# A change to a kernel

A Trainium2 kernel in raw Bass. Each change is traced through the code before it is run; then its result is given, and at the end why.

## The inputs

The reference program's inputs, by name, type and shape:

~~~text
x: float32 [6250, 64]
src: int32 [206250]
dst: int32 [206250]
edge_attr_16: float32 [206250, 16]
edge_attr_32: float32 [206250, 32]
L0_gnn_W1: float32 [80, 64]
L0_gnn_b1: float32 [64]
L0_gnn_Wres: float32 [64, 64]
L0_gnn_bres: float32 [64]
L1_gnn_Wq0: float32 [64, 64]
L1_gnn_bq0: float32 [64]
L1_gnn_Wk0: float32 [64, 64]
L1_gnn_bk0: float32 [64]
L1_gnn_Wv0: float32 [64, 64]
L1_gnn_bv0: float32 [64]
L1_gnn_We0: float32 [32, 64]
L1_gnn_Ws0: float32 [64, 64]
L1_gnn_bs0: float32 [64]
L1_gnn_Wq1: float32 [64, 64]
L1_gnn_bq1: float32 [64]
L1_gnn_Wk1: float32 [64, 64]
L1_gnn_bk1: float32 [64]
L1_gnn_Wv1: float32 [64, 64]
L1_gnn_bv1: float32 [64]
L1_gnn_We1: float32 [32, 64]
L1_gnn_Ws1: float32 [64, 64]
L1_gnn_bs1: float32 [64]
L1_gnn_Wq2: float32 [64, 64]
L1_gnn_bq2: float32 [64]
L1_gnn_Wk2: float32 [64, 64]
L1_gnn_bk2: float32 [64]
L1_gnn_Wv2: float32 [64, 64]
L1_gnn_bv2: float32 [64]
L1_gnn_We2: float32 [32, 64]
L1_gnn_Ws2: float32 [64, 64]
L1_gnn_bs2: float32 [64]
L1_gnn_prelu_a: float32 []
~~~

## The kernel

This version passes the check below. Parts that the changes do not touch are left out, as marked.

~~~python
import numpy as np
from contextlib import ExitStack
import concourse.bass as bass
from concourse import mybir
F32 = mybir.dt.float32
I32 = mybir.dt.int32
BF16 = mybir.dt.bfloat16
ALU = mybir.AluOpType
ACT = mybir.ActivationFunctionType
AX = mybir.AxisListType
BIG = 1.0e30
EPS = 1e-5
T = 8
BE = 128 * T
BIAS = 6
W = 64
class Sizes:
    def __init__(self, n, e):
        self.n = n
        self.e = e
        self.blocks = -(-e // BE)
        self.blocks += self.blocks % 2
        self.tiles = -(-(n + 1 + W) // 128)
        self.nc = self.tiles * 128
        self.idle = n + 1
        self.peel = (self.blocks - 3) % 3
        self.smax = W + self.blocks + -(-(n + 1) // W) + 3 + 3
        assert self.idle + W <= self.nc and self.smax <= 512
class At:
    def __init__(self, i, c):
        self.i, self.c = i, c
    def __add__(self, d):
        return At(self.i, self.c + d)
    def __sub__(self, d):
        return At(self.i, self.c - d)
    @property
    def slot(self):
        return self.c % 3
    def times(self, k, add):
        return self.i * k + (self.c // 3 * k + add)
    def value(self):
        return self.i * 3 + self.c
def gnn_program(nc, z, a):
    ctx = ExitStack()
    with ctx:
        build(nc, z, a, ctx)
def build(nc, z, a, ctx):
    B, NCOL, NT, SM = z.blocks, z.nc, z.tiles, z.smax
    N = z.n
    def sb(name, shape, dt=F32):
        return ctx.enter_context(nc.sbuf_tensor(name, shape, dt))
    def pb(name, shape, dt=F32):
        return ctx.enter_context(nc.psum_tensor(name, shape, dt))
    def sem(name):
        return ctx.enter_context(nc.semaphore(name))
    XR = sb("XR", [128, NT, 64])
    WK = sb("WK", [128, NT, 64])
    hT = sb("hT", [65, NCOL])
    acc = sb("acc", [66, NCOL])
    SQ = sb("SQ", [128, NT, 64])
# ... lines 61 to 70 left out
    cmb = sb("cmb", [128, W], BF16)
    idb = sb("idb", [128, 128], BF16)
    sel = sb("sel", [66, 2, 64])
    e0 = sb("e0", [64, 1])
# ... lines 75 to 92 left out
    G = [sb(f"G{u}", [128, T, 128]) for u in range(3)]
    sdn = [sb(f"sdn{u}", [128, 3 * T], I32) for u in range(3)]
    ea = [sb(f"ea{u}", [128, 256]) for u in range(3)]
    dr = [sb(f"dr{u}", [16, 128], I32) for u in range(3)]
    qw = [sb(f"qw{u}", [W, 192], BF16) for u in range(3)]
    O = [sb(f"O{u}", [128, T, W]) for u in range(3)]
    Ob = [sb(f"Ob{u}", [128, T, W], BF16) for u in range(3)]
    OTs = [sb(f"OTs{u}", [W, T, 128], BF16) for u in range(3)]
    kj = sb("kj", [128, T, 64])
    vj = [sb(f"vj{u}", [128, T, 64]) for u in range(3)]
    vals = [sb(f"vals{u}", [128, T, 66]) for u in range(3)]
    al = [sb(f"al{u}", [128, 2 * T]) for u in range(3)]
    tb = [sb(f"tb{u}", [16, 128]) for u in range(3)]
    flg = [sb(f"flg{u}", [16, 128]) for u in range(3)]
    Fs = sb("Fs", [16, 128])
    fw = [sb(f"fw{u}", [128, T, 8], BF16) for u in range(3)]
    cont = [sb(f"cont{u}", [128, 1]) for u in range(3)]
    cr = sb("cr", [128, 8], BF16)
    fm = sb("fm", [128, T, 2])
    pbm = sb("pbm", [W, T + 1])
    X = sb("X", [W, 2, T + 1])
    Mm = sb("Mm", [W, 2])
    Mb = sb("Mb", [W, 8], BF16)
    X1 = sb("X1", [W, 2, T + 1])
    d1 = sb("d1", [128, T, 2])
    df = sb("df", [W, 2])
    fb = sb("fb", [W, 66])
    dd = sb("dd", [128, T, 2])
    pE = [pb(f"pE{u}", [128, T * 64]) for u in range(3)]
    pOT = pb("pOT", [W, T * 128], BF16)
    pY = pb("pY", [128, 512])
    pQ = pb("pQ", [128, 512])
    pS = pb("pS", [128, 512])
    pG = pb("pG", [128, 512])
    pAT = pS[0:16, 0:128]
    pFb = pS[:, 128:144]
    pMn = pS[0:W, 160:160 + 5 * (T + 1)]
    pMe = pS[:, 256:256 + 5 * T]
    pFac = pG[0:66, 64:65]
    def dram(name, shape, dt=F32):
        return nc.dram_tensor(name, shape, dt, kind="Internal").ap()
    PT = dram("PT", [NCOL, 192], BF16)
    KV = [dram(f"KV{l}", [NCOL, 128]) for l in range(3)]
    QT = [dram(f"QT{l}", [NCOL, 192], BF16) for l in range(3)]
    queue = {k: [] for k in "VAPGS"}
    done = {k: sem(f"done_{k}") for k in "VAPG"}
    count = dict.fromkeys("VAPG", 0)
    def op(k, f, *waits):
        count[k] += 1
        def run(e):
            for s, v in waits:
                e.wait_ge(s, v)
            f(e).then_inc(done[k], 1)
        queue[k].append(run)
        return done[k], count[k]
    def dma(k, s, n, f, *waits):
        def run(e):
            for q, v in waits:
                e.wait_ge(q, v)
            f(e).then_inc(s, 16)
        queue[k].append(run)
        return s, n
    def last(k):
        return done[k], count[k]
    s_w = sem("s_w")
    nw = [0]
    def load(out, src, k="S"):
        nw[0] += 16
        dma(k, s_w, nw[0], lambda e, out=out, src=src: e.dma_start(out, src))
    def row(v, m):
        return v.rearrange("(a m) -> a m", a=1) if m else v
    s_x = sem("s_x")
    s_fl = sem("s_fl")
# ... lines 166 to 207 left out
    op("V", lambda e: e.tensor_copy(cmb[:, :], cmat[:, :]), g_t)
    op("V", lambda e: e.tensor_copy(idb[:, :], ident[:, :]), g_t)
    io_t = op("V", lambda e: e.tensor_copy(iof[:, :], ioi[:, :]), g_t)
    op("V", lambda e: e.tensor_copy(flf[:, :, :], fl[:, :, :]), fl_t)
    v = op("V", lambda e: e.tensor_tensor(wi[:, 0, :], fl[:, 1, :], fl[:, 0, :], ALU.subtract))
    v = op("V", lambda e: e.tensor_scalar(wi[:, 1, :], wi[:, 0, :], 6, None, ALU.arith_shift_right), v)
    v = op("V", lambda e: e.memset(pe_[:, :, :], 0.0), v)
    v = op("V", lambda e: e.memset(pe_[:, 3, :], 1.0), v)
    v = op("V", lambda e: e.tensor_copy(pe_[:, 0, 0:B], wi[:, 1, :]), v)
    v = op("V", lambda e: e.tensor_scalar(pe_[:, 0, 0:B], pe_[:, 0, 0:B], 1.0, None, ALU.add), v)
    v = op("V", lambda e: e.tensor_tensor_scan(pe_[:, 1, 1:B + 1], pe_[:, 3, 0:B], pe_[:, 0, 0:B], 0.0,
                                               ALU.mult, ALU.add), v)
    v = op("V", lambda e: e.scalar_tensor_tensor(pe_[:, 2, 0:B], pe_[:, 1, 0:B], -float(W), flf[:, 0, :],
                                                 ALU.mult, ALU.add), v)
    v = op("V", lambda e: e.tensor_tensor(pe_[:, 0, 0:B - 1], pe_[:, 2, 1:B], pe_[:, 2, 0:B - 1], ALU.subtract), v)
    v = op("V", lambda e: e.memset(pe_[:, 0, B - 1:B], 0.0), v)
    HB = B // 2
    for k in range(2):
        op("P", lambda e, k=k: e.matmul(pQ[0:HB, k:k + 1], pe_[:, 1, 1 + k:B + 1:2], ones[0:1, 0:1],
                                        start=True, stop=True), v, g_t)
        op("P", lambda e, k=k: e.matmul(pQ[0:HB, 2 + k:3 + k], pe_[:, 0, k:B:2], ones[0:1, 0:1],
                                        start=True, stop=True))
    p = op("P", lambda e: e.matmul(pQ[:, 4:5], ones[0:1, :], flf[:, 0, 0:1], start=True, stop=True))
    v = op("V", lambda e: e.tensor_copy(pcol[0:HB, :, :], pQ[0:HB, 0:4].rearrange("p (a b) -> p a b", a=2)), p)
    f0 = sb("f0", [128, 1])
    op("V", lambda e: e.tensor_copy(f0[:, :], pQ[:, 4:5]))
    for k in range(2):
        op("V", lambda e, k=k: e.tensor_scalar(cmp_[0:HB, k, :], iof[0:HB, :], pcol[0:HB, 0, k:k + 1], None,
                                               ALU.is_ge), v)
        v2 = op("V", lambda e, k=k: e.tensor_scalar(dlh[0:HB, k, :], ones[0:HB, :], pcol[0:HB, 1, k:k + 1], None,
                                                    ALU.mult))
    for k in range(2):
        op("P", lambda e, k=k: e.matmul(pS[:, 0:SM], ones[0:HB, :], cmp_[0:HB, k, :],
                                        start=k == 0, stop=k == 1), v2)
    for k in range(2):
        p = op("P", lambda e, k=k: e.matmul(pG[:, 0:SM], dlh[0:HB, k, :], cmp_[0:HB, k, :],
                                            start=k == 0, stop=k == 1))
    idle = float(z.idle)
    v = op("V", lambda e: e.scalar_tensor_tensor(bf[:, :], iof[:, :], float(W), pG[:, 0:SM], ALU.mult, ALU.add), p)
    v = op("V", lambda e: e.tensor_scalar(bf[:, :], bf[:, :], f0[:, 0:1], idle, ALU.add, ALU.min), v)
    v3 = op("V", lambda e: e.tensor_scalar(cmp_[:, 0, :], pS[:, 0:SM], float(B), idle, ALU.is_ge, ALU.mult), v)
    v = op("V", lambda e: e.tensor_tensor(bf[:, :], bf[:, :], cmp_[:, 0, :], ALU.max), v3)
    op("V", lambda e: e.tensor_copy(tbl[:, 1, :], bf[:, :]), v)
    op("V", lambda e: e.tensor_scalar(tbl[:, 0, :], pS[:, 0:SM], float(B - 1), None, ALU.min))
    v = op("V", lambda e: e.tensor_scalar(n3[:, 0, :], iof[0:1, :], 3.0, 4.0 + z.peel, ALU.mult, ALU.add))
    v = op("V", lambda e: e.tensor_scalar(n3[:, 0, :], n3[:, 0, :], pe_[:, 1, B:B + 1], None, ALU.is_le), v)
    v = op("V", lambda e: e.tensor_reduce(n3[:, 1, 0:1], n3[:, 0, :], AX.X, ALU.add), v)
    t_t = op("V", lambda e: e.tensor_copy(ntr[0:1, :], n3[:, 1, 0:1]), v)
    op("V", lambda e: e.memset(hT[64:65, :], 1.0))
    op("V", lambda e: e.memset(pMe, 0.0))
    op("V", lambda e: e.memset(acc[:, :], 0.0))
    for u in range(3):
        op("V", lambda e, u=u: e.memset(flg[u][:, :], 0.0))
        op("V", lambda e, u=u: e.memset(vals[u][:, :, 64:66], 1.0))
    def norm_rows(xt):
        bank = [pQ, pY]
        v = op("V", lambda e: e.tensor_reduce(st[:, 0, :], XR[:, :, :], AX.X, ALU.add), xt)
        v = op("V", lambda e: e.tensor_scalar(st[:, 0, :], st[:, 0, :], 1.0 / 64, None, ALU.mult), v)
        v = op("V", lambda e: e.tensor_tensor(WK[:, :, :], XR[:, :, :], st[:, 0, :].unsqueeze(2).to_broadcast(
            [128, NT, 64]), ALU.subtract), v)
        sq = SQ[:, :, :]
        v = op("V", lambda e: e.tensor_tensor(sq, WK[:, :, :], WK[:, :, :], ALU.mult), v)
        v = op("V", lambda e: e.tensor_reduce(st[:, 1, :], sq, AX.X, ALU.add), v)
        v = op("V", lambda e: e.tensor_scalar(st[:, 1, :], st[:, 1, :], 1.0 / 64, EPS, ALU.mult, ALU.add), v)
        s = op("A", lambda e: e.activation(st[:, 2, :], st[:, 1, :], ACT.Sqrt), v)
        v = op("V", lambda e: e.reciprocal(st[:, 3, :], st[:, 2, :]), s)
        v = op("V", lambda e: e.tensor_tensor(WK[:, :, :], WK[:, :, :], st[:, 3, :].unsqueeze(2).to_broadcast(
            [128, NT, 64]), ALU.mult), v)
        evs = []
        for c in range(-(-NT // 4)):
            m = min(4, NT - 4 * c)
            for j in range(m):
                w = [v, g_t] if c < 2 else [evs[c - 2]]
                pt = op("P", lambda e, c=c, j=j: e.transpose(bank[c % 2][0:64, 128 * j:128 * j + 128],
                                                             WK[:, 4 * c + j, :], ident[:, :]), *w)
            evs.append(op("A", lambda e, c=c, m=m: e.activation(
                hT[0:64, 512 * c:512 * c + 128 * m], bank[c % 2][0:64, 0:128 * m], ACT.Relu), pt))
        return evs
    s_t = [sem(f"s_t{l}") for l in range(2)]
    nt = [0, 0]
    def tables(evs, lhs_n, weights, kv, qt):
        bank = [pE[0], pE[1]]
        free, qs = [], []
        nt0 = nt[0]
        for c in range(-(-NT // 2)):
            m = min(2, NT - 2 * c)
            g = (c // 2) % 2
            for j in range(m):
                w = [evs[c // 2]] + ([free[c - 2]] if c >= 2 else [w_t])
                pt = op("P", lambda e, c=c, j=j: e.matmul(
                    bank[c % 2][:, lhs_n * j:lhs_n * j + lhs_n], hT[:, 256 * c + 128 * j:256 * c + 128 * j + 128],
                    weights, start=True, stop=True), *w)
            w = [pt] + ([(s_t[g], nt[g])] if c % 2 == 0 and nt[g] else [])
            if c % 2 == 0 and len(qs) > 1:
                w.append(qs[-2])
            ev = op("A", lambda e, c=c, m=m, g=g: e.activation(
                stg[:, g, 2 * (c % 2):2 * (c % 2) + m, 0:lhs_n],
                bank[c % 2][:, 0:lhs_n * m].rearrange("p (t c) -> p t c", t=m), ACT.Copy), *w)
            free.append(ev)
            if c % 2 == 1 or 2 * c + m >= NT:
                t0, tn = 4 * (c // 2), min(4, NT - 4 * (c // 2))
                if kv is not None:
                    nt[g] += 16
                    dma("S", s_t[g], nt[g], lambda e, t0=t0, tn=tn, g=g: e.dma_start(
                        kv[128 * t0:128 * (t0 + tn), :].rearrange("(t p) c -> p t c", p=128),
                        stg[:, g, 0:tn, 0:128]), ev)
                src = stg[:, g, 0:tn, lhs_n - 64:lhs_n]
                hi, mi, lo = (stq[:, g, 0:tn, 64 * k:64 * k + 64] for k in range(3))
                rr = rq[:, 0:tn, :]
                w = [ev] + ([(s_t[g], nt[g] - 16 * (kv is not None))] if c > 3 or nt0 else [])
                v = op("V", lambda e, a=hi, b=src: e.tensor_copy(a, b), *w)
                v = op("V", lambda e, a=rr, b=src, c_=hi: e.tensor_tensor(a, b, c_, ALU.subtract), v)
                v = op("V", lambda e, a=mi, b=rr: e.tensor_copy(a, b), v)
                v = op("V", lambda e, a=lo, b=rr, c_=mi: e.tensor_tensor(a, b, c_, ALU.subtract), v)
                qs.append(v)
                nt[g] += 16
                dma("S", s_t[g], nt[g], lambda e, t0=t0, tn=tn, g=g: e.dma_start(
                    qt[128 * t0:128 * (t0 + tn), :].rearrange("(t p) c -> p t c", p=128),
                    stq[:, g, 0:tn, :]), v)
        return [(s_t[0], nt[0]), (s_t[1], nt[1])]
    def fold(kind, l, rows):
        bank = [pQ, pY]
        bank2 = [pS, pG]
        vt = op("V", lambda e: e.memset(pbm[:, :], 0.0))
        evs = []
        lhs = wr[:, :] if kind == "mean" else wskip[:, l, :]
        for c in range(-(-NCOL // 512)):
            n = min(512, NCOL - 512 * c)
            sl = slice(512 * c, 512 * c + n)
            wc = slice(0, n)
            buf = fbuf[:, 0, 0:n]
            buf2 = fbuf[:, 1, 0:n]
            w = [w_t, vt] if c < 2 else [evs[c - 2]]
            pt = op("P", lambda e, c=c, sl=sl, n=n: e.matmul(bank[c % 2][0:64, 0:n], lhs, hT[:, sl],
                                                             start=True, stop=True), *w)
            pd = op("P", lambda e, c=c, sl=sl, n=n: e.matmul(bank2[c % 2][0:64, 0:n], sel[0:rows, rows - 65, :],
                                                             acc[0:rows, sl], start=True, stop=True))
            v = last("V")
            if kind == "mean":
                v = op("V", lambda e, c=c, n=n, buf=buf: e.tensor_scalar(buf, bank2[c % 2][0:64, 0:n], 1.0, None,
                                                                         ALU.max), vt, v, pd)
            else:
                v = op("V", lambda e, c=c, n=n, buf=buf: e.tensor_scalar(buf, bank2[c % 2][0:64, 0:n], 1e-16, None,
                                                                         ALU.add), vt, v, pd)
            v = op("V", lambda e, buf=buf: e.reciprocal(buf, buf), v)
            v = op("V", lambda e, buf=buf, sl=sl: e.tensor_tensor(buf, acc[0:64, sl], buf, ALU.mult), v)
            v = op("V", lambda e, buf=buf, c=c, n=n: e.tensor_tensor(buf, buf, bank[c % 2][0:64, 0:n], ALU.add), v, pt)
            if kind == "mean":
                v = op("V", lambda e, buf=buf, sl=sl: e.tensor_scalar(hT[0:64, sl], buf, 0.0, None, ALU.max), v)
            elif kind == "mid":
                v = op("V", lambda e, buf=buf, buf2=buf2: e.tensor_scalar(buf2, buf, 0.0, pra[:, 0:1], ALU.min,
                                                                         ALU.mult), v)
                v = op("V", lambda e, buf=buf, buf2=buf2, sl=sl: e.scalar_tensor_tensor(
                    hT[0:64, sl], buf, 0.0, buf2, ALU.max, ALU.add), v)
            else:
                v = op("V", lambda e, buf=buf, sl=sl: e.tensor_copy(hT[0:64, sl], buf), v)
            op("V", lambda e, sl=sl: e.memset(acc[:, sl], 0.0))
            evs.append(v)
        return evs
    def add_rows(evs):
        bank = [pE[0], pE[1]]
        out = []
        for c in range(-(-NT // 8)):
            m = min(8, NT - 8 * c)
            for j in range(m):
                t = 8 * c + j
                w = [evs[t // 4]] + ([out[c - 2]] if c >= 2 else [])
                pt = op("P", lambda e, c=c, j=j, t=t: e.transpose(bank[c % 2][:, 64 * j:64 * j + 64],
                                                                  hT[0:64, 128 * t:128 * t + 128],
                                                                  ident[0:64, 0:64]), *w)
            out.append(op("V", lambda e, c=c, m=m: e.tensor_tensor(
                XR[:, 8 * c:8 * c + m, :], XR[:, 8 * c:8 * c + m, :],
                bank[c % 2][:, 0:64 * m].rearrange("p (t c) -> p t c", t=m), ALU.add), pt))
        return out
    spare = sem("spare")
    def edge_pass(name, kind, l, heads, start, qtab, kvtab, eat, ready):
        H, C = heads, 64 // heads
        scale = 1.0 / float(np.sqrt(np.float32(C)))
        att = kind == "att"
        AR = 64 + H
        if att:
            order = {
                "V": ["B scan", "A cont", "A last", "B fm", "B fhi", "B flo", "B cr", "A kj", "B pbm",
                      "B X1", "B X", "B Mm", "B Mhi", "B Mlo", "B df", "A vj", "B d1", "B d", "A prod",
                      "B vals", "A alpha", "A flag", "C facc", "C acc", "Z O"],
                "P": ["B Fb"] + [f"A OT{m}" for m in range(T)] + [f"B Mn{j}" for j in range(T + 1)]
                     + ["C fac"] + [f"C agg{j}" for j in range(5)] + [f"B Me{j}" for j in range(T)]
                     + [f"C agg{j}" for j in range(5, T)] + [f"A q{j}" for j in range(3 * T)]
                     + ["Z e0", "Z e1", "A aT"],
                "A": ["A tb", "A OTs", "B fb", "B fbw", "B w", "Z Ob"],
            }
        else:
            order = {
                "V": ["Z O", "C acc"],
                "P": ["A e0"] + [f"A q{j}" for j in range(3 * T)] + [f"Z OT{m}" for m in range(T)]
                     + [f"B agg{j}" for j in range(T)],
                "A": ["Z Ob", "A relu", "Z OTs"],
            }
        lead = {"Z": 2, "A": 1, "B": 0, "C": -1}
        prog = {k: sem(f"{name}_{k}") for k in "VPA"}
        s_i = [sem(f"{name}_i{u}") for u in range(3)]
        s_l = [sem(f"{name}_l{u}") for u in range(3)]
        s_g = [sem(f"{name}_g{u}") for u in range(3)]
        stage = {k: {o[2:]: o[0] for o in order[k]} for k in order}
        pos = {k: {o[2:]: n for n, o in enumerate(order[k])} for k in order}
        K = {k: len(order[k]) for k in order}
        NL = 4 if att else 2
        def val(k, o, s):
            t4 = s + (BIAS - lead[stage[k][o]])
            return t4.times(3 * K[k], 0) + (t4.c % 3) * K[k] + pos[k][o] + 1
        def after(e, k, o, s):
            e.wait_ge(prog[k], val(k, o, s))
        def hold(e):
            e.sem_inc(spare, 1)
        def ge16(e, sems, per, s):
            e.wait_ge(sems[s.slot], s.times(16 * per, 16 * per))
        def v_O(e, s):
            u = s.slot
            ge16(e, s_i, 1, s)
            after(e, "P", "agg7", s - 3)
            return e.scalar_tensor_tensor(
                O[u][:, :, :], sdn[u][:, T:2 * T].unsqueeze(2).to_broadcast([128, T, W]),
                bf[:, bass.ds(s.value(), 1)],
                iof[:, 0:W].unsqueeze(1).to_broadcast([128, T, W]), ALU.subtract, ALU.is_equal)
        def v_last(e, s):
            u = s.slot
            after(e, "P", f"Mn{T}", s - 3)
            return e.tensor_tensor(fw[u][:, :, 2 * H:2 * H + 1], sdn[u][:, T:2 * T].unsqueeze(2),
                                   sdn[u][:, 2 * T:3 * T].unsqueeze(2), ALU.not_equal)
        def v_cont(e, s):
            u, before = s.slot, (s - 1).slot
            if isinstance(s.i, int) and s.i == 0 and s.c == 0:
                return e.memset(cont[u][:, :], 0.0)
            return e.tensor_scalar(cont[u][:, :], sdn[before][:, 2 * T - 1:2 * T],
                                   bf[:, bass.ds(s.value(), 1)], None, ALU.is_equal)
        def v_kj(e, s):
            u = s.slot
            ge16(e, s_g, T, s)
            after(e, "P", "e1", s)
            after(e, "V", "alpha", s - 1)
            return e.tensor_tensor(kj[:, :, :], G[u][:, :, 0:64],
                                   pE[u][:, :].rearrange("p (j c) -> p j c", c=64), ALU.add)
        def v_vj(e, s):
            u = s.slot
            return e.tensor_tensor(vj[u][:, :, :], G[u][:, :, 64:128],
                                   pE[u][:, :].rearrange("p (j c) -> p j c", c=64), ALU.add)
        def v_prod(e, s):
            after(e, "V", "kj", s)
            after(e, "P", "q23", s)
            return e.tensor_tensor(kj[:, :, :], kj[:, :, :], pQ[:, :].rearrange("p (j c) -> p j c", c=64), ALU.mult)
        def v_alpha(e, s):
            u = s.slot
            after(e, "V", "prod", s)
            return e.tensor_reduce(al[u][:, 0:H * T].rearrange("p (h j) -> p j h", h=H),
                                   kj[:, :, :].rearrange("p j (h c) -> p j h c", h=H), AX.X, ALU.add)
        def v_flag(e, s):
            u = s.slot
            after(e, "A", "tb", s)
            return e.tensor_tensor(flg[u][0:H * T, 1:128], tb[u][0:H * T, 0:127], tb[u][0:H * T, 1:128],
                                   ALU.subtract)
        def v_scan(e, s):
            u = s.slot
            after(e, "V", "flag", s)
            after(e, "P", "aT", s)
            return e.tensor_tensor_scan(Fs[0:H * T, :], flg[u][0:H * T, :], pAT[0:H * T, :], -BIG, ALU.add, ALU.max)
        def v_fm(e, s):
            u = s.slot
            after(e, "P", "Fb", s)
            after(e, "V", "last", s)
            return e.tensor_tensor(fm[:, :, 0:H], pFb[:, 0:H * T].rearrange("p (h j) -> p j h", h=H),
                                   fw[u][:, :, 2 * H:2 * H + 1].to_broadcast([128, T, H]), ALU.mult)
        def v_fhi(e, s):
            after(e, "V", "fm", s)
            return e.tensor_copy(fw[s.slot][:, :, 0:H], fm[:, :, 0:H])
        def v_flo(e, s):
            u = s.slot
            after(e, "V", "fhi", s)
            return e.tensor_tensor(fw[u][:, :, H:2 * H], fm[:, :, 0:H], fw[u][:, :, 0:H], ALU.subtract)
        NM = 2 * H + 1
        pmn = pMn[:, 0:(T + 1) * NM].rearrange("p (j h) -> p j h", h=NM)
        pme = pMe[:, 0:T * NM].rearrange("p (j h) -> p j h", h=NM)
        def v_cr(e, s):
            u = s.slot
            after(e, "V", "cont", s)
            return e.tensor_scalar(cr[:, 0:NM], pme[:, T - 1, :], cont[u][:, 0:1], None, ALU.mult)
        def v_pbm(e, s):
            after(e, "P", f"Mn{T}", s)
            return e.tensor_scalar(pbm[:, :], pmn[:, :, 2 * H], -1.0, BIG, ALU.add, ALU.mult)
        def v_X1(e, s):
            after(e, "V", "pbm", s)
            return e.tensor_tensor(X1[:, 0:H, :], pmn[:, :, 0:H].rearrange("p j h -> p h j"),
                                   pbm[:, :].unsqueeze(1).to_broadcast([W, H, T + 1]), ALU.add)
        def v_X(e, s):
            after(e, "V", "X1", s)
            return e.tensor_tensor(X[:, 0:H, :], pmn[:, :, H:2 * H].rearrange("p j h -> p h j"),
                                   X1[:, 0:H, :], ALU.add)
        def v_Mm(e, s):
            after(e, "V", "X", s)
            return e.tensor_reduce(Mm[:, 0:H], X[:, 0:H, :], AX.X, ALU.max)
        def v_Mhi(e, s):
            after(e, "V", "Mm", s)
            return e.tensor_copy(Mb[:, 0:H], Mm[:, 0:H])
        def v_Mlo(e, s):
            after(e, "V", "Mhi", s)
            return e.tensor_tensor(Mb[:, H:2 * H], Mm[:, 0:H], Mb[:, 0:H], ALU.subtract)
        def v_df(e, s):
            after(e, "A", "fbw", s - 1)
            return e.tensor_tensor(df[:, 0:H], X[:, 0:H, T], Mm[:, 0:H], ALU.subtract)
        def v_d1(e, s):
            u = s.slot
            after(e, "P", f"Me{T - 1}", s)
            return e.tensor_tensor(d1[:, :, 0:H], al[u][:, 0:H * T].rearrange("p (h j) -> p j h", h=H),
                                   pme[:, :, 0:H], ALU.subtract)
        def v_d(e, s):
            after(e, "V", "d1", s)
            return e.tensor_tensor(dd[:, :, 0:H], d1[:, :, 0:H], pme[:, :, H:2 * H], ALU.subtract)
        def v_vals(e, s):
            u = s.slot
            after(e, "A", "w", s)
            after(e, "V", "vj", s)
            return e.tensor_tensor(
                vals[u][:, :, 0:64].rearrange("p j (h c) -> p j h c", h=H),
                vj[u][:, :, :].rearrange("p j (h c) -> p j h c", h=H),
                vals[u][:, :, 64:64 + H].unsqueeze(3).to_broadcast([128, T, H, C]), ALU.mult)
        base_of = {}
        def v_facc(e, s):
            base_of[s.c] = e.value_load(tbl[0:1, 1, bass.ds(s.value(), 1)], min_val=0, max_val=z.idle)
            after(e, "P", "agg7", s)
            after(e, "V", "acc", s - 1)
            c = acc[0:AR, bass.ds(base_of[s.c], 1)]
            return e.tensor_scalar(c, c, pFac[0:AR, :], None, ALU.mult)
        def v_acc(e, s):
            if att:
                after(e, "V", "facc", s)
            else:
                base_of[s.c] = e.value_load(tbl[0:1, 1, bass.ds(s.value(), 1)], min_val=0, max_val=z.idle)
                after(e, "V", "acc", s - 1)
            after(e, "P", "agg7", s)
            c = acc[0:AR, bass.ds(base_of[s.c], W)]
            return e.tensor_tensor(c, c, pG[0:AR, 0:64], ALU.add)
        def p_e0(e, s):
            u = s.slot
            ge16(e, s_l, NL, s)
            if att:
                after(e, "V", "vj", s - 3)
                return e.matmul(pE[u][:, 0:256], ea[u][:, 0:128], bd32[:, l, :], start=True, stop=True)
            after(e, "A", "relu", s - 3)
            return e.matmul(pE[u][:, :], ea[u][:, 0:128], bd16[:, :], start=True, stop=False)
        def p_e1(e, s):
            u = s.slot
            return e.matmul(pE[u][:, 256:512], ea[u][:, 128:256], bd32[:, l, :], start=True, stop=True)
        def p_OT(e, s, m):
            u = s.slot
            if m == 0:
                after(e, "A", "Ob", s)
                hold(e)
            return e.transpose(pOT[:, 128 * m:128 * m + 128], Ob[u][:, m, :], idb[:, :])
        def p_q(e, s, n):
            u = s.slot
            j, k = n // 3, n % 3
            if n == 0:
                after(e, "A", "OTs", s)
                hold(e)
            out = pQ if att else pE[u]
            return e.matmul(out[:, 64 * j:64 * j + 64], OTs[u][:, j, :], qw[u][:, 64 * k:64 * k + 64],
                            start=att and k == 0, stop=k == 2 if att else n == 3 * T - 1)
        def p_aT(e, s):
            u = s.slot
            after(e, "V", "alpha", s)
            hold(e)
            return e.transpose(pAT[0:H * T, :], al[u][:, 0:H * T], ident[:, :])
        def p_Fb(e, s):
            after(e, "V", "scan", s)
            hold(e)
            return e.transpose(pFb[:, 0:H * T], Fs[0:H * T, :], ident[0:H * T, 0:H * T])
        def p_Mn(e, s, j):
            u = s.slot
            if j == 0:
                after(e, "V", "cr", s)
                hold(e)
            lhs = cmb[:, :] if j == T else Ob[u][:, j, :]
            rhs = cr[:, 0:NM] if j == T else fw[u][:, j, 0:NM]
            return e.matmul(pmn[:, j, :], lhs, rhs, start=True, stop=True)
        def p_Me(e, s, j):
            u = s.slot
            if j == 0:
                after(e, "V", "Mlo", s)
                hold(e)
            return e.matmul(pme[:, j, :], OTs[u][:, j, :], Mb[:, 0:NM],
                            start=True, stop=True)
        def p_agg(e, s, j):
            u = s.slot
            if j == 0:
                if att:
                    after(e, "V", "vals", s)
                else:
                    after(e, "A", "relu", s)
                after(e, "V", "acc", s - 1)
            return e.matmul(pG[0:AR, 0:64], vals[u][:, j, 0:AR], O[u][:, j, :], start=j == 0, stop=j == T - 1)
        def p_fac(e, s):
            after(e, "A", "fbw", s)
            after(e, "V", "acc", s - 1)
            return e.matmul(pFac[0:AR, :], fb[:, 0:AR], e0[:, :], start=True, stop=True)
        def a_tb(e, s):
            u = s.slot
            ge16(e, s_l, NL, s)
            after(e, "V", "flag", s - 3)
            return e.activation(tb[u][0:H * T, :], dr[u][0:H * T, :], ACT.Identity, scale=BIG)
        def a_Ob(e, s):
            u = s.slot
            after(e, "V", "O", s)
            after(e, "P", f"Mn{T}" if att else "OT7", s - 3)
            return e.activation(Ob[u][:, :, :], O[u][:, :, :], ACT.Copy)
        def a_OTs(e, s):
            u = s.slot
            after(e, "P", "OT7", s)
            after(e, "P", "Me7" if att else "q23", s - 3)
            return e.activation(OTs[u][:, :, :], pOT[:, :].rearrange("p (a b) -> p a b", a=T), ACT.Copy)
        def a_fb(e, s):
            after(e, "V", "df", s)
            after(e, "P", "fac", s - 1)
            return e.activation(
                fb[:, 0:64].rearrange("p (h c) -> p h c", h=H),
                df[:, 0:H].unsqueeze(2).to_broadcast([W, H, C]), ACT.Exp, scale=scale)
        def a_fbw(e, s):
            return e.activation(fb[:, 64:64 + H], df[:, 0:H], ACT.Exp, scale=scale)
        def a_w(e, s):
            u = s.slot
            after(e, "V", "d", s)
            after(e, "P", "agg7", s - 3)
            return e.activation(vals[u][:, :, 64:64 + H], dd[:, :, 0:H], ACT.Exp, scale=scale)
        def a_relu(e, s):
            u = s.slot
            after(e, "P", "q23", s)
            after(e, "P", "agg7", s - 3)
            return e.activation(vals[u][:, :, 0:64], pE[u][:, :].rearrange("p (j c) -> p j c", c=64), ACT.Relu)
        table = {"V": dict(fm=v_fm, fhi=v_fhi, flo=v_flo, X1=v_X1, Mhi=v_Mhi, Mlo=v_Mlo, d1=v_d1, O=v_O, last=v_last, cont=v_cont, kj=v_kj, vj=v_vj, prod=v_prod, alpha=v_alpha,
                           flag=v_flag, scan=v_scan, cr=v_cr, pbm=v_pbm, X=v_X, Mm=v_Mm, df=v_df,
                           d=v_d, vals=v_vals, facc=v_facc, acc=v_acc),
                 "P": dict(e0=p_e0, e1=p_e1, OT=p_OT, q=p_q, aT=p_aT, Fb=p_Fb, Mn=p_Mn, Me=p_Me, agg=p_agg,
                           fac=p_fac),
                 "A": dict(tb=a_tb, OTs=a_OTs, Ob=a_Ob, fb=a_fb, fbw=a_fbw, w=a_w, relu=a_relu)}
        def emit(e, k, t, stages):
            for n, o in enumerate(order[k]):
                if o[0] not in stages:
                    t4 = t + BIAS
                    e.wait_ge(prog[k], t4.times(3 * K[k], 0) + t4.c % 3 * K[k] + n)
                    e.sem_inc(prog[k], 1)
                    continue
                s = t + lead[o[0]]
                f = table[k].get(o[2:])
                if f is None:
                    part = o[2:].rstrip("0123456789")
                    table[k][part](e, s, int(o[2 + len(part):])).then_inc(prog[k], 1)
                else:
                    f(e, s).then_inc(prog[k], 1)
        def count_of(e):
            return e.value_load(ntr[0:1, 0:1], min_val=1, max_val=(SM - 3 - z.peel) // 3)
        def engine(k):
            def run(e):
# ... lines 668 to 682 left out
                e.wait_ge(prog[k], val_end(k, n))
                hold(e)
            return run
        def val_end(k, n):
            return n * (3 * K[k]) + (BIAS + 4 + z.peel) * K[k]
        def loads(e, s):
# ... lines 689 to 691 left out
            after(e, "V", "cont" if att else "O", s - 2 if att else s - 3)
            e.dma_start(sdn[u][:, :], a["sdn"][bass.ds(b, 1)].rearrange("a p c -> (a p) c")).then_inc(s_i[u], 16)
            after(e, "P", "q23", s - 3)
            e.dma_start(ea[u][:, 0:eat.shape[2]], eat[bass.ds(b, 1)].rearrange("a p c -> (a p) c")).then_inc(s_l[u], 16)
# ... lines 696 to 701 left out
        def sync(e):
            for w in ready:
                e.wait_ge(*w)
            n = count_of(e)
            for c in range(3 + z.peel):
                loads(e, At(0, c))
            with e.Fori(0, n) as i:
                for c in range(3 + z.peel, 6 + z.peel):
                    loads(e, At(i, c))
        def gathers(e, s):
            u = s.slot
            ge16(e, s_i, 1, s)
            hold(e)
            after(e, "V", "vj", s - 3)
            hold(e)
            for j in range(T):
                e.indirect_dma_start(G[u][:, j, :], None, kvtab,
                                     bass.IndirectOffsetOnAxis(ap=sdn[u][:, j:j + 1], axis=0)).then_inc(s_g[u], 16)
        def pool(e):
            for w in ready:
                e.wait_ge(*w)
            n = count_of(e)
            for c in range(3 + z.peel):
                gathers(e, At(0, c))
            with e.Fori(0, n) as i:
                for c in range(3 + z.peel, 6 + z.peel):
                    gathers(e, At(i, c))
        for k in "VPA":
            queue[k].append(engine(k))
        queue["S"].append(sync)
        if att:
            queue["G"].append(pool)
    evs = norm_rows(x_t)
    ready = tables(evs, 64, w1[:, :], None, PT)
    vt = last("V")
    edge_pass("m", "mean", 0, 1, {"V": [t_t], "P": [w_t, vt], "A": [t_t]}, PT, None, a["ea16"], ready + [t_t])
    evs = fold("mean", 0, 65)
    out = add_rows(evs)
    evs = norm_rows(out[-1])
    for l in range(3):
        ready = tables(evs, 192, wkvq[:, l, :], KV[l], QT[l])
        vt = op("V", lambda e: e.memset(Mb[:, :], 1.0))
        edge_pass(f"a{l}", "att", l, 2 if l < 2 else 1, {"V": [], "P": [vt], "A": [vt]},
                  QT[l], KV[l], a["ea32"], ready + [t_t])
        evs = fold("mid" if l < 2 else "last", l, 66 if l < 2 else 65)
    out = add_rows(evs)
    s_o = sem("s_o")
    full = N // 128
    o1 = dma("S", s_o, 16, lambda e: e.dma_start(
        a["out"][0:128 * full, :].rearrange("(t p) c -> p t c", p=128), XR[:, 0:full, :]), out[-1])
    if N % 128:
        o1 = dma("S", s_o, 32, lambda e: e.dma_start(a["out"][128 * full:N, :], XR[0:N % 128, full, :]))
    queue["S"].append(lambda e: e.wait_ge(*o1))
    block = ctx.enter_context(nc.Block())
    @block.sync
    def _(e):
        for f in queue["S"]:
            f(e)
    @block.gpsimd
    def _(e):
        for f in queue["G"]:
            f(e)
    @block.scalar
    def _(e):
        for f in queue["A"]:
            f(e)
    @block.vector
    def _(e):
        for f in queue["V"]:
            f(e)
    @block.tensor
    def _(e):
        for f in queue["P"]:
            f(e)
# ... lines 776 to 803 left out
def arrays_of(inputs, z):
    out = layout(*(np.asarray(inputs[k]) for k in ("x", "src", "dst", "edge_attr_16", "edge_attr_32")), z)
    for k in ("W1", "b1", "Wres", "bres"):
        out[k] = np.asarray(inputs["L0_gnn_" + k])
    for l in range(3):
        for k in ("Wq", "bq", "Wk", "bk", "Wv", "bv", "We", "Ws", "bs"):
            out[f"{k}{l}"] = np.asarray(inputs[f"L1_gnn_{k}{l}"])
    out["prelu"] = np.asarray(inputs["L1_gnn_prelu_a"]).reshape(1)
    return out
def kernel(**inputs):
    import concourse.bacc as bacc
    from concourse.bass_utils import run_bass_kernel_spmd
    z = Sizes(inputs["x"].shape[0], inputs["src"].shape[0])
    arrays = arrays_of(inputs, z)
    nc = bacc.Bacc("TRN2", target_bir_lowering=False, num_devices=1)
    a = {k: nc.dram_tensor(f"in_{k}", v.shape, mybir.dt.from_np(v.dtype), kind="ExternalInput").ap()
         for k, v in arrays.items()}
    a["out"] = nc.dram_tensor("out_0", (z.n, 64), F32, kind="ExternalOutput").ap()
    gnn_program(nc, z, a)
    r = run_bass_kernel_spmd(nc, [{f"in_{k}": v for k, v in arrays.items()}], core_ids=[0])
    return r.results[0]["out_0"]
~~~

## The check

Each version is built for the chip and then run in the instruction-level simulator with its race detector on. The run must end, and the outputs must be finite and agree with the reference within bounds. A version can fail by a data race, a semaphore race, a deadlock, NaN or inf, wrong values, a read of memory that it has not written, or a refusal by the build. The simulator fills memory that was never written with NaN and refuses most reads of bytes that still belong to an earlier tile. The race detector takes semaphore waits and drains, with what follows from them, as order. Queue order serves between TensorE's matmuls and transposes, except in the row-tile case below; on another engine it does not order a compute instruction's write after an earlier compute instruction's read, whatever the distance. It also counts as data races, when nothing orders them, two engines on one PSUM bank and 32-partition quadrant, reads included; two matmuls from different row tiles of one tiling mode into one bank and quadrant; and two Pool instructions in which different Q7 cores both read or both write the same 16 partitions, the cores being counted from each operand's start partition. A wait on an engine's compute instruction covers its earlier compute instructions. Most reads of SBUF or PSUM bytes last written under another tensor's name are refused, padding included.

## Change 1, to the kernel above

~~~diff
--- before.py
+++ after.py
@@ -8,7 +8,7 @@
 ALU = mybir.AluOpType
 ACT = mybir.ActivationFunctionType
 AX = mybir.AxisListType
-BIG = 1.0e30
+BIG = 2.0 ** 99
 EPS = 1e-5
 T = 8
 BE = 128 * T
@@ -109,11 +109,12 @@
     cont = [sb(f"cont{u}", [128, 1]) for u in range(3)]
     cr = sb("cr", [128, 8], BF16)
     fm = sb("fm", [128, T, 2])
-    pbm = sb("pbm", [W, T + 1])
+    onb = sb("onb", [1, W], BF16)
+    cb = sb("cb", [1, 2, 4 * (T + 1)], BF16)
+    lm = [sb(f"lm{u}", [128, T]) for u in range(3)]
     X = sb("X", [W, 2, T + 1])
     Mm = sb("Mm", [W, 2])
     Mb = sb("Mb", [W, 8], BF16)
-    X1 = sb("X1", [W, 2, T + 1])
     d1 = sb("d1", [128, T, 2])
     df = sb("df", [W, 2])
     fb = sb("fb", [W, 66])
@@ -126,8 +127,8 @@
     pG = pb("pG", [128, 512])
     pAT = pS[0:16, 0:128]
     pFb = pS[:, 128:144]
-    pMn = pS[0:W, 160:160 + 5 * (T + 1)]
-    pMe = pS[:, 256:256 + 5 * T]
+    pMn = pY[0:W, 0:4 * (T + 1)]
+    pMe = pS[:, 256:256 + 6 * T]
     pFac = pG[0:66, 64:65]
     def dram(name, shape, dt=F32):
         return nc.dram_tensor(name, shape, dt, kind="Internal").ap()
@@ -255,6 +256,11 @@
     t_t = op("V", lambda e: e.tensor_copy(ntr[0:1, :], n3[:, 1, 0:1]), v)
     op("V", lambda e: e.memset(hT[64:65, :], 1.0))
     op("V", lambda e: e.memset(pMe, 0.0))
+    op("V", lambda e: e.memset(onb[:, :], 1.0))
+    c0 = op("V", lambda e: e.memset(cb[:, :, :], 0.0))
+    for h in range(2):
+        op("V", lambda e, h=h: e.memset(cb[:, h, 0:(T + 1) * (2 * h + 2)].rearrange(
+            "p (j m) -> p j m", m=2 * h + 2)[:, :, 0:h + 1], -BIG), c0)
     op("V", lambda e: e.memset(acc[:, :], 0.0))
     for u in range(3):
         op("V", lambda e, u=u: e.memset(flg[u][:, :], 0.0))
@@ -328,7 +334,7 @@
     def fold(kind, l, rows):
         bank = [pQ, pY]
         bank2 = [pS, pG]
-        vt = op("V", lambda e: e.memset(pbm[:, :], 0.0))
+        vt = op("V", lambda e: e.memset(df[:, :], 0.0))
         evs = []
         lhs = wr[:, :] if kind == "mean" else wskip[:, l, :]
         for c in range(-(-NCOL // 512)):
@@ -387,14 +393,15 @@
         AR = 64 + H
         if att:
             order = {
-                "V": ["B scan", "A cont", "A last", "B fm", "B fhi", "B flo", "B cr", "A kj", "B pbm",
-                      "B X1", "B X", "B Mm", "B Mhi", "B Mlo", "B df", "A vj", "B d1", "B d", "A prod",
-                      "B vals", "A alpha", "A flag", "C facc", "C acc", "Z O"],
-                "P": ["B Fb"] + [f"A OT{m}" for m in range(T)] + [f"B Mn{j}" for j in range(T + 1)]
-                     + ["C fac"] + [f"C agg{j}" for j in range(5)] + [f"B Me{j}" for j in range(T)]
-                     + [f"C agg{j}" for j in range(5, T)] + [f"A q{j}" for j in range(3 * T)]
-                     + ["Z e0", "Z e1", "A aT"],
-                "A": ["A tb", "A OTs", "B fb", "B fbw", "B w", "Z Ob"],
+                "V": ["B fhi", "B fm", "B flo", "B cr", "A kj", "B X", "B Mhi", "B Mm", "B Mlo",
+                      "B df", "A vj", "B d1", "B d", "Z cont", "Z last", "B vals", "A prod", "A alpha",
+                      "A flag", "C facc", "C acc", "A scan", "Z O"],
+                "P": ["B Fb", "B Mc"] + [f"B Mf{j}" for j in range(T)] + [f"B Mn{j}" for j in range(T)]
+                     + [f"B Mf{T}", f"B Mn{T}"] + [f"A OT{m}" for m in range(T)]
+                     + [f"B Me{j}" for j in range(T)] + ["C fac"] + [f"C agg{j}" for j in range(4)]
+                     + [f"A q{j}" for j in range(3 * T)] + [f"C agg{j}" for j in range(4, T)]
+                     + ["Z e0", "A aT", "Z e1"],
+                "A": ["A tb", "B fb", "B fbw", "A OTs", "B w", "Z lb", "Z Ob"],
             }
         else:
             order = {
@@ -431,13 +438,13 @@
                 iof[:, 0:W].unsqueeze(1).to_broadcast([128, T, W]), ALU.subtract, ALU.is_equal)
         def v_last(e, s):
             u = s.slot
-            after(e, "P", f"Mn{T}", s - 3)
-            return e.tensor_tensor(fw[u][:, :, 2 * H:2 * H + 1], sdn[u][:, T:2 * T].unsqueeze(2),
-                                   sdn[u][:, 2 * T:3 * T].unsqueeze(2), ALU.not_equal)
+            ge16(e, s_i, 1, s)
+            return e.tensor_tensor(lm[u][:, :], sdn[u][:, T:2 * T], sdn[u][:, 2 * T:3 * T], ALU.not_equal)
         def v_cont(e, s):
             u, before = s.slot, (s - 1).slot
             if isinstance(s.i, int) and s.i == 0 and s.c == 0:
                 return e.memset(cont[u][:, :], 0.0)
+            ge16(e, s_i, 1, s - 1)
             return e.tensor_scalar(cont[u][:, :], sdn[before][:, 2 * T - 1:2 * T],
                                    bf[:, bass.ds(s.value(), 1)], None, ALU.is_equal)
         def v_kj(e, s):
@@ -470,45 +477,36 @@
             after(e, "V", "flag", s)
             after(e, "P", "aT", s)
             return e.tensor_tensor_scan(Fs[0:H * T, :], flg[u][0:H * T, :], pAT[0:H * T, :], -BIG, ALU.add, ALU.max)
-        def v_fm(e, s):
-            u = s.slot
+        def masked(e, s, out):
+            return e.tensor_tensor(out, pFb[:, 0:H * T].rearrange("p (h j) -> p j h", h=H),
+                                   lm[s.slot][:, :].unsqueeze(2).to_broadcast([128, T, H]), ALU.mult)
+        def v_fhi(e, s):
             after(e, "P", "Fb", s)
             after(e, "V", "last", s)
-            return e.tensor_tensor(fm[:, :, 0:H], pFb[:, 0:H * T].rearrange("p (h j) -> p j h", h=H),
-                                   fw[u][:, :, 2 * H:2 * H + 1].to_broadcast([128, T, H]), ALU.mult)
-        def v_fhi(e, s):
+            after(e, "P", f"Mn{T}", s - 3)
+            return masked(e, s, fw[s.slot][:, :, 0:H])
+        def v_fm(e, s):
+            return masked(e, s, fm[:, :, 0:H])
+        def v_flo(e, s):
+            u = s.slot
             after(e, "V", "fm", s)
-            return e.tensor_copy(fw[s.slot][:, :, 0:H], fm[:, :, 0:H])
-        def v_flo(e, s):
-            u = s.slot
-            after(e, "V", "fhi", s)
             return e.tensor_tensor(fw[u][:, :, H:2 * H], fm[:, :, 0:H], fw[u][:, :, 0:H], ALU.subtract)
-        NM = 2 * H + 1
-        pmn = pMn[:, 0:(T + 1) * NM].rearrange("p (j h) -> p j h", h=NM)
-        pme = pMe[:, 0:T * NM].rearrange("p (j h) -> p j h", h=NM)
+        pmn = pMn[:, 0:(T + 1) * 2 * H].rearrange("p (j h) -> p j h", h=2 * H)
+        pme = pMe[:, 0:T * 3 * H].rearrange("p (j h) -> p j h", h=3 * H)
         def v_cr(e, s):
             u = s.slot
             after(e, "V", "cont", s)
-            return e.tensor_scalar(cr[:, 0:NM], pme[:, T - 1, :], cont[u][:, 0:1], None, ALU.mult)
-        def v_pbm(e, s):
+            return e.tensor_scalar(cr[:, 0:3 * H], pme[:, T - 1, :], cont[u][:, 0:1], None, ALU.mult)
+        def v_X(e, s):
             after(e, "P", f"Mn{T}", s)
-            return e.tensor_scalar(pbm[:, :], pmn[:, :, 2 * H], -1.0, BIG, ALU.add, ALU.mult)
-        def v_X1(e, s):
-            after(e, "V", "pbm", s)
-            return e.tensor_tensor(X1[:, 0:H, :], pmn[:, :, 0:H].rearrange("p j h -> p h j"),
-                                   pbm[:, :].unsqueeze(1).to_broadcast([W, H, T + 1]), ALU.add)
-        def v_X(e, s):
-            after(e, "V", "X1", s)
-            return e.tensor_tensor(X[:, 0:H, :], pmn[:, :, H:2 * H].rearrange("p j h -> p h j"),
-                                   X1[:, 0:H, :], ALU.add)
+            return e.tensor_reduce(X[:, 0:H, :], pmn.rearrange("p j (k h) -> p h j k", h=H), AX.X, ALU.add)
+        def v_Mhi(e, s):
+            after(e, "V", "X", s)
+            return e.tensor_reduce(Mb[:, 0:H], X[:, 0:H, :], AX.X, ALU.max)
         def v_Mm(e, s):
-            after(e, "V", "X", s)
             return e.tensor_reduce(Mm[:, 0:H], X[:, 0:H, :], AX.X, ALU.max)
-        def v_Mhi(e, s):
+        def v_Mlo(e, s):
             after(e, "V", "Mm", s)
-            return e.tensor_copy(Mb[:, 0:H], Mm[:, 0:H])
-        def v_Mlo(e, s):
-            after(e, "V", "Mhi", s)
             return e.tensor_tensor(Mb[:, H:2 * H], Mm[:, 0:H], Mb[:, 0:H], ALU.subtract)
         def v_df(e, s):
             after(e, "A", "fbw", s - 1)
@@ -580,20 +578,32 @@
             after(e, "V", "scan", s)
             hold(e)
             return e.transpose(pFb[:, 0:H * T], Fs[0:H * T, :], ident[0:H * T, 0:H * T])
+        def p_Mc(e, s):
+            after(e, "V", "X", s - 1)
+            return e.matmul(pMn[:, 0:(T + 1) * 2 * H], onb[0:1, :], cb[0:1, H - 1, 0:(T + 1) * 2 * H],
+                            start=True, stop=False)
+        def p_Mf(e, s, j):
+            u = s.slot
+            if j == 0:
+                after(e, "A", "Ob", s)
+                hold(e)
+            lhs = cmb[:, :] if j == T else Ob[u][:, j, :]
+            rhs = cr[:, 2 * H:3 * H] if j == T else fw[u][:, j, 2 * H:3 * H]
+            return e.matmul(pmn[:, j, 0:H], lhs, rhs, start=False, stop=False)
         def p_Mn(e, s, j):
             u = s.slot
             if j == 0:
                 after(e, "V", "cr", s)
                 hold(e)
             lhs = cmb[:, :] if j == T else Ob[u][:, j, :]
-            rhs = cr[:, 0:NM] if j == T else fw[u][:, j, 0:NM]
-            return e.matmul(pmn[:, j, :], lhs, rhs, start=True, stop=True)
+            rhs = cr[:, 0:2 * H] if j == T else fw[u][:, j, 0:2 * H]
+            return e.matmul(pmn[:, j, :], lhs, rhs, start=False, stop=j == T)
         def p_Me(e, s, j):
             u = s.slot
             if j == 0:
                 after(e, "V", "Mlo", s)
                 hold(e)
-            return e.matmul(pme[:, j, :], OTs[u][:, j, :], Mb[:, 0:NM],
+            return e.matmul(pme[:, j, :], OTs[u][:, j, :], Mb[:, 0:3 * H],
                             start=True, stop=True)
         def p_agg(e, s, j):
             u = s.slot
@@ -613,6 +623,12 @@
             ge16(e, s_l, NL, s)
             after(e, "V", "flag", s - 3)
             return e.activation(tb[u][0:H * T, :], dr[u][0:H * T, :], ACT.Identity, scale=BIG)
+        def a_lb(e, s):
+            u = s.slot
+            after(e, "V", "last", s)
+            after(e, "P", f"Mn{T}", s - 3)
+            return e.activation(fw[u][:, :, 2 * H:3 * H], lm[u][:, :].unsqueeze(2).to_broadcast([128, T, H]),
+                                ACT.Copy, scale=BIG)
         def a_Ob(e, s):
             u = s.slot
             after(e, "V", "O", s)
@@ -641,12 +657,12 @@
             after(e, "P", "q23", s)
             after(e, "P", "agg7", s - 3)
             return e.activation(vals[u][:, :, 0:64], pE[u][:, :].rearrange("p (j c) -> p j c", c=64), ACT.Relu)
-        table = {"V": dict(fm=v_fm, fhi=v_fhi, flo=v_flo, X1=v_X1, Mhi=v_Mhi, Mlo=v_Mlo, d1=v_d1, O=v_O, last=v_last, cont=v_cont, kj=v_kj, vj=v_vj, prod=v_prod, alpha=v_alpha,
-                           flag=v_flag, scan=v_scan, cr=v_cr, pbm=v_pbm, X=v_X, Mm=v_Mm, df=v_df,
+        table = {"V": dict(fm=v_fm, fhi=v_fhi, flo=v_flo, Mhi=v_Mhi, Mlo=v_Mlo, d1=v_d1, O=v_O, last=v_last, cont=v_cont, kj=v_kj, vj=v_vj, prod=v_prod, alpha=v_alpha,
+                           flag=v_flag, scan=v_scan, cr=v_cr, X=v_X, Mm=v_Mm, df=v_df,
                            d=v_d, vals=v_vals, facc=v_facc, acc=v_acc),
-                 "P": dict(e0=p_e0, e1=p_e1, OT=p_OT, q=p_q, aT=p_aT, Fb=p_Fb, Mn=p_Mn, Me=p_Me, agg=p_agg,
+                 "P": dict(e0=p_e0, e1=p_e1, OT=p_OT, q=p_q, aT=p_aT, Mc=p_Mc, Mf=p_Mf, Fb=p_Fb, Mn=p_Mn, Me=p_Me, agg=p_agg,
                            fac=p_fac),
-                 "A": dict(tb=a_tb, OTs=a_OTs, Ob=a_Ob, fb=a_fb, fbw=a_fbw, w=a_w, relu=a_relu)}
+                 "A": dict(tb=a_tb, lb=a_lb, OTs=a_OTs, Ob=a_Ob, fb=a_fb, fbw=a_fbw, w=a_w, relu=a_relu)}
         def emit(e, k, t, stages):
             for n, o in enumerate(order[k]):
                 if o[0] not in stages:
@@ -740,7 +756,7 @@
     evs = norm_rows(out[-1])
     for l in range(3):
         ready = tables(evs, 192, wkvq[:, l, :], KV[l], QT[l])
-        vt = op("V", lambda e: e.memset(Mb[:, :], 1.0))
+        vt = op("V", lambda e: e.memset(Mb[:, :], BIG))
         edge_pass(f"a{l}", "att", l, 2 if l < 2 else 1, {"V": [], "P": [vt], "A": [vt]},
                   QT[l], KV[l], a["ea32"], ready + [t_t])
         evs = fold("mid" if l < 2 else "last", l, 66 if l < 2 else 65)
~~~

### Trace

1. The diff, in order.
 - `BIG` becomes 2^99.
 - `pbm` and `X1` go; `onb`, `cb`, `lm0..2` arrive.
 - `pMn` moves from pS to pY; `pMe` widens to 48 columns.
 - Setup memsets `onb` and `cb`; `fold` memsets `df`.
 - The three engine orders change: `scan` to A; `cont`, `last` to Z; `lb`, `Mc`, `Mf` are new; fhi, fm, X, Mhi and Mm are recast.
 - The waits of `last`, `cont`, `fhi`, `fm` and `X` change.
 - `Mb` is memset to BIG.

2. New constants. `cb` is [1,2,36]. For h=0, columns 0:18 are viewed by twos and column 0 gets -BIG; for h=1, 0:36 by fours, columns 0:2. The second memset waits on `c0`. The layer's `vt` comes later on V, and P waits on it (`"P": [vt]`), which covers `onb` and `cb`. Does any removed name remain? `fold` now uses `df`, and `v_pbm`, `v_X1` and `NM` have no uses left.

3. Arithmetic in pY. `Mc` writes -BIG to [j, 0:H] and 0 to [j, H:2H] with start=True. `Mf` adds BIG where a last edge exists: 2^99 is exact in bf16, so the sum is exactly 0. `Mn` then adds hi and lo. Issue order per j is Mc, Mf, Mn, and for T Mf8, Mn8; the Trainium skill's PSUM page says TensorE writes land in issue order. The start clears bits in bank pY, quadrants 0 and 1 only, and no other start falls in pY during the pass. Mc sets the bits on all 36 (H=2) or 18 (H=1) columns, so later matmuls add. Is Mc's K=1 against K=128 a row-tile conflict? Only one row tile of the small mode is used, at partition 0; K=128 is the whole array, another mode. No conflict.

4. Values. `X` sums k of `"p j (k h) -> p h j k"`: column kH+h, as hi then lo. An empty column gives -BIG, Mhi -BIG, Mlo 0. `pme` is the one-hot times Mb: hi, lo, and BIG for a matching edge. `cr[:, 0:3H]` carries BIG*cont, replacing the former count 1. 3H=6 fits both `cr` and `fw` (8 columns). At s=0 `cont` is memset to 0 and pS holds finite data. `flg` is a difference of integers times 2^99, far from overflow for such node counts.

5. pS hand-offs at trip t. Fb(t) waits scan(t), which ran at the end of trip t-1 after d(t-1). V's fhi waits Fb; fm and cr read after that wait. Me(t) waits Mlo(t), later on V than cr. d1 waits Me7; aT(t+1) waits alpha(t+1), which is after d. scan(t+1) waits aT. Fb(t+1) waits scan(t+1). No overlap in that bank remains.

6. pY hand-offs. V X(t) waits Mn8(t); `Mc` has `after(e, "V", "X", s - 1)`. Earlier users: norm_rows reads pY on A, and P waits on every `evs` entry in `tables`. For later layers fold's V reads precede `vt`.

7. Can `sdn` be overwritten under a gather? Load s waits cont(s-2), now run at trip s-4. In that trip V runs kj(s-3) at position 4, before cont at 13, and kj waits `ge16(e, s_g, T, s)`. So gathers(s-3) are complete; O(s-3) and last(s-3) ran at trip s-5. The added `ge16(e, s_i, 1, s - 1)` in cont makes its read of the earlier sdn safe, and the next increment of that semaphore, load s+2, waits on cont(s) itself. Closed, for both data and semaphore.

8. `lm` and `fw`. last(s) writes lm at trip s-2. Readers of s-3: fhi and fm at trip s-3 (flo waits fm), and lb(s-3) on A at trip s-5; df at trip s-2 precedes last in V's order and waits fbw(s-3), later than that lb. lb(s) waits last(s) and Mn8(s-3), which also covers Mf8. Mf0(s) waits Ob(s), and lb precedes Ob on A. fhi waits Mn8(s-3). The column ranges 0:H, H:2H, 2H:3H do not overlap.

9. Same-engine V reuse. fm(t) overwrites what flo(t-1) read: Mn0(t-1) waited cr(t-1), after flo, and X(t-1) waited Mn8. cont(s) over cr(s-3): the same chain. Mb(t) over Me(t-1): d1(t-1) waited Me7. X and Mm over df(t-1): vals(t-1) waited w, which follows fbw on A, itself waiting df. Fs: scan(t+1) follows fhi(t), which waited Fb(t). Reads after writes: Mhi waits X, Mlo waits Mm, which covers Mhi; flo waits fm, which covers fhi.

10. `fold` memsets df after the last facc, which waited agg7; fac, earlier on P, waited fbw, the last reader of df on A. Ordered.

11. Deadlock, trip t. P runs Fb, Mc, Mf0..7, Mn0..7, Mf8, Mn8, OT(t+1), Me(t), fac(t-1), agg0-3(t-1), q(t+1), agg4-7, e0, aT, e1. A runs tb(t+1), fb(t), fbw, OTs(t+1), w, lb(t+2), Ob(t+2). fb needs df(t) and fac(t-1); fac needs Me and fbw(t-1). OTs needs OT7, earlier on P. q needs OTs. vals needs w, which needs d, which needs Me7. prod needs q23, and neither q nor OTs needs vals(t). aT needs alpha; scan needs aT; facc and acc before it need agg7(t-1), ahead of aT on P. lb needs last, ahead of vals on V. O needs agg7(t-1). No cycle. For the first trip X(-1) and similar are idle counts that emit posts.

12. Loads of ea wait q23(s-3); q waited OTs, and tb still precedes OTs on A, so both waits on s_l precede the next increment. Lines of `loads` and `engine` are partly left out; the waits on dr and qw cannot be followed further.

13. Legality. `Mhi` reduces max into bf16: max selects and does not accumulate, so a low-precision-add check has little to object to. `lb` uses Copy with scale; the Trainium skill's ScalarE page gives func(scale*in+bias), and its page on the ScalarE activation tables mentions special operand handling for Copy only by id. The recast `fhi` and `fm` have one PSUM input each. SBUF growth is a few hundred bytes at most.

14. Stop flags: only Mn8 carries stop, as a whole group opened by Mc; X reads after it.

15. No fault was found. The riskiest new access is pY's accumulation and its rewrite by Mc, closed by the wait on `X` of s-1; next is the sdn reload, closed by kj ahead of cont. Residual risk lies in the builder's view of a bf16 max reduce and of a scaled Copy. The forecast is a pass.

Verdict before the run: it passes the check (chance of passing: 79 in 100).

### Result

The version passed the check.

## Why change 1 passed

A near version failed with a data race:

~~~text
PsumBankConflict: PSUM bank conflict (core 0): PE WRITE(pG) and the earlier DVE READ(pG) both use PSUM bank 7, partitions 0-31, and nothing orders them: the earlier instruction is DVE instruction #509 and engine PE is only synchronized with DVE instructions through #508.
Prior Instruction I-4387 : DVE TensorTensor out=[dt.float32@acc_set:R[DVE_tmp_4390][[6400, 65], [1, 64]]] in=[dt.float32@acc_set:R[DVE_tmp_4390][[6400, 65], [1, 64]], dt.float32@pG_set:[[512, 65], [1, 64]]] op=AluOpType.add  update:S[m_V]++1
[cut]
~~~

From that version to this one (the hunks that bear on the fault; 8 others are left out):

~~~diff
--- before.py
+++ after.py
@@ -335,5 +335,5 @@
         bank = [pQ, pY]
         bank2 = [pS, pG]
-        vt = last("V")
+        vt = op("V", lambda e: e.memset(df[:, :], 0.0))
         evs = []
         lhs = wr[:, :] if kind == "mean" else wskip[:, l, :]
~~~

The place where the near version broke is the hand-off from an edge pass to `fold`. In an edge pass each compute instruction increments `prog`, for instance `m_V`, and not `done`. `last("V")` returns only the count kept by `op`, so it names an instruction queued before the pass. The change removes `pbm`, whose memset in `fold` also served as the ordering token. It keeps a real instruction: `vt = op("V", lambda e: e.memset(df[:, :], 0.0))`. That instruction is queued on V after the pass and increments `done_V`. For `c < 2` the first matmul waits on `[w_t, vt]`, and `pd` follows it on P. By the check, a wait on an engine's compute instruction covers its earlier compute instructions, so the last `acc` of the pass is covered.

The near version has `vt = last("V")`. Its message fits: a DVE add with `update:S[m_V]++1` reads pG, DVE instruction #509, while PE is synchronised only through #508. The PE write is likely the `pd` matmul of `c = 1`, since `bank2 = [pS, pG]`; the shown part of the message does not print that instruction. The deciding rule, one bank and quadrant on two engines with nothing ordering them, comes from the message, and the Trainium skill's PSUM page agrees.

On a chip. No chip run of this version is shown, and a pass in the simulator leaves that open.

The trace in hindsight. The forecast was right. Steps 5 to 9 carry it inside the attention pass, and their trips, positions and column counts recount correctly. No conclusion is false here; one detail of step 9 is loose, since `a_fbw` holds no wait of its own and the wait on `df` is in `a_fb`, just ahead of it on A. Step 10 tests the `df` memset only against the readers of `df`; that the memset is also what orders `fold`'s writes of pS and pG after the pass's last `acc` is not stated. Step 6 follows pY only into the pass: its `vt` is the `Mb` memset of the layer loop, not this one, and `fold`'s writes of pY after the pass are not traced. Step 15 ranks pY and the sdn reload above this hand-off. The pass settles the builder doubts of step 13, the bf16 max reduce and the Copy with a scale, both of which were guesses. Step 12 stopped at left-out lines for the waits on dr and qw.

To carry over. When a change removes a buffer whose memset is also waited on as an ordering token, check that its replacement is a compute instruction, the loop's last on that engine or one queued after the loop, and counted by the waited semaphore; a saved count of an instruction queued before the loop orders nothing in it.
